# Reordered FFN and scan setup across the engines, partition-major scratch layout for the pair vectors, and a different PSUM pair for the group-end B projection

A Trainium2 kernel in raw Bass, reviewed for correctness before it was run.

## The reference

~~~python
import numpy as np
import jax
import jax.numpy as jnp
def _softmax(x, axis=-1):
    return jax.nn.softmax(x, axis=axis)
def _gelu(x):
    return jax.nn.gelu(x, approximate=True)
def _silu(x):
    return jax.nn.silu(x)
def _sigmoid(x):
    return jax.nn.sigmoid(x)
def _layernorm(x, axis=-1, eps=1e-05):
    m = jnp.mean(x, axis=axis, keepdims=True)
    v = jnp.var(x, axis=axis, keepdims=True)
    return (x - m) / jnp.sqrt(v + eps)
def _scatter_add(tgt, idx, src, axis=0):
    return tgt.at[idx].add(src)
def _segment_sum(src, seg, n):
    return jax.ops.segment_sum(src, seg, n)
kernel_name = 'mk_prb_d1_jaxref_r8_42e1d9'
def setup_inputs(seed: int=0):
    np.random.seed(seed)
    _w = jnp.asarray
    def _L0_attn_setup():
        import jax, jax.numpy as jnp
        import numpy as np
        HID = 512
        NH = 128
        HD = 64
        DIN = NH * HD
        G = 8
        N = 128
        K = 4
        CS = 32
        EPS = 1e-05
        GROUP_SIZE = DIN // G
        CONV_DIM = DIN + 2 * G * N
        PROJ = DIN + CONV_DIM + NH
        def segment_sum(x):
            k = x.shape[-1]
            xe = jnp.broadcast_to(x[..., None], x.shape + (k,))
            xe = jnp.where(jnp.tril(jnp.ones((k, k), bool), -1), xe, 0.0)
            s = jnp.cumsum(xe, axis=-2)
            return jnp.where(jnp.tril(jnp.ones((k, k), bool), 0), s, -jnp.inf)
        key = jax.random.key(seed)
        ks = jax.random.split(key, 9)
        std = 0.02
        return {'hidden_states': jax.random.normal(ks[0], (2, 256, HID), jnp.float32), 'in_proj_w': jax.random.normal(ks[1], (PROJ, HID), jnp.float32) * std, 'conv_w': jax.random.normal(ks[2], (CONV_DIM, 1, K), jnp.float32) * 0.1, 'conv_b': jax.random.normal(ks[3], (CONV_DIM,), jnp.float32) * 0.01, 'dt_bias': jax.random.uniform(ks[4], (NH,), jnp.float32, -4.0, -2.0), 'A_log': jnp.log(jax.random.uniform(ks[5], (NH,), jnp.float32, 1.0, 16.0)), 'D': jnp.ones((NH,), jnp.float32), 'norm_w': jnp.ones((DIN,), jnp.float32), 'out_proj_w': jax.random.normal(ks[8], (HID, DIN), jnp.float32) * std}
    _L0_attn_in = _L0_attn_setup()
    def _L0_ffn_setup():
        import jax, jax.numpy as jnp
        import numpy as np
        GROUP_SIZE = 32
        key = jax.random.key(seed)
        k_x, k_w, k_b, k_se, k_zp = jax.random.split(key, 5)
        B, S, IN_CH, OUT_CH = (4, 256, 512, 512)
        n_groups = IN_CH // GROUP_SIZE
        x = jax.random.normal(k_x, (B, S, IN_CH), dtype=jnp.float32)
        weight = jax.random.normal(k_w, (OUT_CH, IN_CH), dtype=jnp.float32) * 0.02
        bias = jax.random.normal(k_b, (OUT_CH,), dtype=jnp.float32)
        exp = jax.random.randint(k_se, (OUT_CH, n_groups, 1), -10, -6).astype(jnp.float32)
        weight_scale = jnp.exp2(exp)
        weight_zp = jax.random.randint(k_zp, (OUT_CH, n_groups, 1), 0, 16).astype(jnp.float32)
        return {'x': x, 'weight': weight, 'bias': bias, 'weight_scale': weight_scale, 'weight_zp': weight_zp}
    _L0_ffn_in = _L0_ffn_setup()
    _d = {'L0_attn_hidden_states': _L0_attn_in['hidden_states'], 'L0_attn_in_proj_w': _L0_attn_in['in_proj_w'], 'L0_attn_conv_w': _L0_attn_in['conv_w'], 'L0_attn_conv_b': _L0_attn_in['conv_b'], 'L0_attn_dt_bias': _L0_attn_in['dt_bias'], 'L0_attn_A_log': _L0_attn_in['A_log'], 'L0_attn_D': _L0_attn_in['D'], 'L0_attn_norm_w': _L0_attn_in['norm_w'], 'L0_attn_out_proj_w': _L0_attn_in['out_proj_w'], 'L0_ffn_weight': _L0_ffn_in['weight'], 'L0_ffn_bias': _L0_ffn_in['bias'], 'L0_ffn_weight_scale': _L0_ffn_in['weight_scale'], 'L0_ffn_weight_zp': _L0_ffn_in['weight_zp']}
    _x0 = _d['L0_attn_hidden_states']
    _d['L0_attn_hidden_states'] = jax.random.normal(jax.random.fold_in(jax.random.key(seed), 1), (1, 1024, 512), dtype=_x0.dtype)
    del _x0
    return _d
def reference(L0_attn_hidden_states, L0_attn_in_proj_w, L0_attn_conv_w, L0_attn_conv_b, L0_attn_dt_bias, L0_attn_A_log, L0_attn_D, L0_attn_norm_w, L0_attn_out_proj_w, L0_ffn_weight, L0_ffn_bias, L0_ffn_weight_scale, L0_ffn_weight_zp):
    def _L0_attn_ref(hidden_states, in_proj_w, conv_w, conv_b, dt_bias, A_log, D, norm_w, out_proj_w):
        import jax, jax.numpy as jnp
        import numpy as np
        HID = 512
        NH = 128
        HD = 64
        DIN = NH * HD
        G = 8
        N = 128
        K = 4
        CS = 32
        EPS = 1e-05
        GROUP_SIZE = DIN // G
        CONV_DIM = DIN + 2 * G * N
        PROJ = DIN + CONV_DIM + NH
        def segment_sum(x):
            k = x.shape[-1]
            xe = jnp.broadcast_to(x[..., None], x.shape + (k,))
            xe = jnp.where(jnp.tril(jnp.ones((k, k), bool), -1), xe, 0.0)
            s = jnp.cumsum(xe, axis=-2)
            return jnp.where(jnp.tril(jnp.ones((k, k), bool), 0), s, -jnp.inf)
        b, l, _ = hidden_states.shape
        zxbcdt = hidden_states @ in_proj_w.T
        gate = zxbcdt[..., :DIN]
        xBC = zxbcdt[..., DIN:DIN + CONV_DIM]
        dt = zxbcdt[..., DIN + CONV_DIM:]
        conv = jax.lax.conv_general_dilated(jnp.transpose(xBC, (0, 2, 1)), conv_w, (1,), [(K - 1, 0)], feature_group_count=CONV_DIM, dimension_numbers=('NCH', 'OIH', 'NCH'))
        xBC = jax.nn.silu(jnp.transpose(conv + conv_b[None, :, None], (0, 2, 1)))
        x = xBC[..., :DIN].reshape(b, l, NH, HD)
        B = xBC[..., DIN:DIN + G * N].reshape(b, l, G, N)
        C = xBC[..., DIN + G * N:].reshape(b, l, G, N)
        B = jnp.repeat(B, NH // G, axis=2)
        C = jnp.repeat(C, NH // G, axis=2)
        A = -jnp.exp(A_log)
        dt = jax.nn.softplus(dt + dt_bias)
        pad = (CS - l % CS) % CS
        def padl(t):
            return jnp.pad(t, [(0, 0), (0, pad)] + [(0, 0)] * (t.ndim - 2))
        D_res = D[None, None, :, None] * padl(x)
        xs = x * dt[..., None]
        Adt = A[None, None, :] * dt
        nc = (l + pad) // CS
        def chunk(t):
            return padl(t).reshape((b, nc, CS) + t.shape[2:])
        xs, B, C = (chunk(xs), chunk(B), chunk(C))
        Ac = jnp.transpose(chunk(Adt), (0, 3, 1, 2))
        A_cumsum = jnp.cumsum(Ac, axis=-1)
        L = jnp.exp(segment_sum(Ac))
        Gm = jnp.einsum('bcihn,bcjhn->bhcij', C, B)
        Y_diag = jnp.einsum('bhcij,bcjhd->bcihd', Gm * L, xs)
        decay_states = jnp.exp(A_cumsum[..., -1:] - A_cumsum)
        states = jnp.einsum('bckhn,bhck,bckhd->bchdn', B, decay_states, xs)
        A_tail = jnp.pad(A_cumsum[..., -1], ((0, 0), (0, 0), (1, 0)))
        decay_chunk = jnp.exp(segment_sum(A_tail))
        states = jnp.concatenate([jnp.zeros_like(states[:, :1]), states], axis=1)
        new_states = jnp.einsum('bhzc,bchdn->bzhdn', decay_chunk, states)
        states = new_states[:, :-1]
        state_decay = jnp.exp(A_cumsum)
        Y_off = jnp.einsum('bckhn,bchdn,bhck->bckhd', C, states, state_decay)
        y = (Y_diag + Y_off).reshape(b, l + pad, NH, HD) + D_res
        y = y[:, :l].reshape(b, l, DIN)
        y = y * jax.nn.silu(gate)
        yg = y.reshape(b, l, G, GROUP_SIZE)
        var = jnp.mean(yg * yg, axis=-1, keepdims=True)
        y = (yg * jax.lax.rsqrt(var + EPS)).reshape(b, l, DIN) * norm_w
        return y @ out_proj_w.T
    def _L0_ffn_ref(x, weight, bias, weight_scale, weight_zp):
        import jax, jax.numpy as jnp
        import numpy as np
        GROUP_SIZE = 32
        out_ch, in_ch = weight.shape
        w_g = weight.reshape(out_ch, in_ch // GROUP_SIZE, GROUP_SIZE)
        q = jnp.clip(jnp.round(w_g / weight_scale + weight_zp), 0.0, 15.0)
        dq = ((q - weight_zp) * weight_scale).reshape(out_ch, in_ch)
        return jnp.einsum('bsi,oi->bso', x, dq) + bias
    x = L0_attn_hidden_states
    xn = _layernorm(x, axis=-1)
    x = x + _L0_attn_ref(xn, L0_attn_in_proj_w, L0_attn_conv_w, L0_attn_conv_b, L0_attn_dt_bias, L0_attn_A_log, L0_attn_D, L0_attn_norm_w, L0_attn_out_proj_w) + _L0_ffn_ref(xn, L0_ffn_weight, L0_ffn_bias, L0_ffn_weight_scale, L0_ffn_weight_zp)
    return x
_drawn_inputs = setup_inputs
def setup_inputs(seed=0):
    import zlib
    import numpy as np
    out = dict(_drawn_inputs(seed))
    spreads = {'L0_attn_D': (1.0, 0.2), 'L0_attn_norm_w': (1.0, 0.2)}
    factors = {}
    for name, (base, spread) in spreads.items():
        noise = np.random.default_rng([zlib.crc32(name.encode()), seed]).standard_normal(out[name].shape)
        drawn = base * np.exp(spread * noise) if base else spread * noise
        out[name] = jnp.asarray(drawn.astype(out[name].dtype))
    for name, factor in factors.items():
        out[name] = (out[name] * factor).astype(out[name].dtype)
    return out
~~~

## The kernel before

This version passed the check below.

Parts that the change does not touch are left out, as marked.

~~~python
from contextlib import ExitStack
import concourse.bass as bass
from concourse import mybir
P = 128
F32 = mybir.dt.float32
F32R = mybir.dt.float32r
ALU = mybir.AluOpType
ACT = mybir.ActivationFunctionType
SEQ, HID = 1024, 512
HEADS, HEAD_DIM = 128, 64
GROUPS, STATE = 8, 128
INNER = HEADS * HEAD_DIM
GROUP_CH = INNER // GROUPS
CONV_DIM = INNER + 2 * GROUPS * STATE
PROJ = INNER + CONV_DIM + HEADS
TAPS = 4
EPS = 1e-5
QUANT_GROUP, QUANT_MAX = 32, 15.0
KT = HID // P
HALF = 512
CH = P
NCH = SEQ // CH
CPB = HALF // CH
PAIRS = INNER // P
PPG = PAIRS // GROUPS
# ... lines 26 to 28 left out
VEC = 66
NEG_ACS, DT, WD, DEC, DCOL, NCOL = 0, 16, 32, 48, 64, 65
MR = CH // 2
FAR = -1e30
INV_W = HID * HID // QUANT_GROUP // P
START = 2
ROUND = 12582912.0
def mamba_ffn_kernel(nc, x, w_in, conv_par, dt_bias, a_log, d_pairs, norm_w, w_out, w_ffn, b_ffn, q_scale, q_zp, out):
    with ExitStack() as ctx:
        def sb(name, shape, dt=F32):
            return ctx.enter_context(nc.sbuf_tensor(name, shape, dt))
        def sem(name):
            return ctx.enter_context(nc.semaphore(name))
# ... lines 42 to 92 left out
        ps = ctx.enter_context(nc.psum_tensor("ps", [P, 8, HALF], F32))
        ps_a, ps_t, ps_n, ps_y = (ps[:, 2 * i:2 * i + 2, :] for i in range(4))
        def flat(two_banks):
            return two_banks.rearrange("p b n -> p (b n)")
        def ffn_ps(i):
            return ps[:, 4 + i % 4, :]
        fa, ft, fn, fy = flat(ps_a), flat(ps_t), flat(ps_n), flat(ps_y)
        ecs_d = nc.dram_tensor("exp_cumsum", [HEADS, SEQ], F32, kind="Internal").ap()
        acs_d = nc.dram_tensor("acs_parts", [2, HEADS, SEQ], F32, kind="Internal").ap()
        inv_d = nc.dram_tensor("inverse_scales", [HID // QUANT_GROUP, HID], F32, kind="Internal").ap()
        vec_d = nc.dram_tensor("pair_vectors", [PAIRS, P, VEC], F32, kind="Internal").ap()
        x_in = [sem(f"x_in{s}") for s in range(2)]
        par_in, bias_in = sem("par_in"), sem("bias_in")
        scale_in, inv_ready, inv_out = sem("scale_in"), sem("inv_ready"), sem("inv_out")
        ffn_in = [sem(f"ffn_in{kt}") for kt in range(KT)]
        raw_in = [sem(f"raw_in{s}") for s in range(2)]
        cpar_in = [sem(f"cpar_in{s}") for s in range(2)]
        vec_in = [sem(f"vec_in{s}") for s in range(2)]
        row_in, wo_in = sem("row_in"), sem("wo_in")
        scratch_out, out_done = sem("scratch_out"), sem("out_done")
# ... lines 113 to 137 left out
        TURN_AT = 4
        HH = SEQ // P * 2
# ... lines 140 to 145 left out
        def _(sp):
# ... lines 147 to 163 left out
            for h in range(2):
                sp.dma_start(dpar[h * 64:h * 64 + 64, 0, :], d_pairs[h:h + 1, :].to_broadcast([64, PAIRS])).then_inc(par_in, 16)
            sp.dma_start(dpar[:, 1, :], norm_w).then_inc(par_in, 16)
            load_cpar(0, 0)
            load_cpar(1, PAIRS)
# ... lines 169 to 185 left out
            load_ffn(2)
            load_ffn(3)
            load_cpar(0, PAIRS + GROUPS, 1)
            sp.wait_ge(dt_step, 19)
            sp.dma_start(acs_d[0], wo_hi[:, 4 * HID:6 * HID].bitcast(F32)).then_inc(scratch_out, 16)
            sp.dma_start(acs_d[1], wo_lo[:, 4 * HID:6 * HID].bitcast(F32)).then_inc(scratch_out, 16)
            sp.wait_ge(dt_act, 4 + NCH + 2)
            sp.dma_start(ecs_d, zs[:, :]).then_inc(scratch_out, 16)
            sp.wait_ge(vec_kept, 6)
            sp.dma_start(vec_d.rearrange("q p v -> p q v"), tt.rearrange("p (q v) -> p q v", v=VEC)).then_inc(scratch_out, 16)
            sp.wait_ge(scratch_out, 64)
            sp.wait_ge(bias_added, 8)
            with sp.Fori(0, GROUPS) as g:
                with sp.Fori(0, PPG // 2) as pp:
                    for par in range(2):
                        q = g * PPG + pp * 2 + par
                        p = pp * 2 + par
                        load_w(1, q + X0 + 1, slot_no(g, p))
                        load_w(0, q + Z0, slot_no(g, p))
                        load_cpar((1 + par) % 2, (q + 1), conv_no(g, p) - 1)
                        sp.wait_ge(res_added, START + q)
                        sp.dma_start(vec[par][:, :], vec_d.rearrange("q p v -> (q p) v")[bass.ds(q * P, P), :]).then_inc(vec_in[par], 16)
                        sp.wait_ge(wo_hi_ready, START + q)
                        sp.wait_ge(wo_lo_ready, START + q)
                        sp.dma_start(wo_raw[:, :], w_out[bass.ds(q * P, P), :]).then_inc(wo_in, 16)
                        sp.wait_ge(row_spread, START + q * 4)
                        for part in range(2):
                            sp.dma_start(acs_row[MR + 2 * part:MR + 2 * part + 2, :].bitcast(F32),
                                         acs_d[part][bass.ds(q * 2, 2), :]).then_inc(row_in, 16)
                        sp.wait_ge(y_summed, START + q)
                        for h in range(2):
                            sp.dma_start(yoff[h * HEAD_DIM:(h + 1) * HEAD_DIM, CH:],
                                         ecs_d[bass.ds(q * 2 + h, 1), CH:].to_broadcast([HEAD_DIM, SEQ - CH])).then_inc(yoff_in, 16)
                gn = (g + 1) % GROUPS
                load_w(1, gn + C0, slot_no(g, PPG))
# ... lines 221 to 225 left out
            for i in range(8):
                sp.wait_ge(tile_added, START + 8 * (GROUPS - 1) + i + 1)
                sp.dma_start(out.rearrange("(i p) o -> p i o", p=P)[:, i, :], acc[:, i, :]).then_inc(out_done, 16)
            sp.wait_ge(out_done, 8 * 16)
        @block.gpsimd
        def _(pool):
            eng = nc.gpsimd
            eng.memset(ident[:, :], 0.0).then_inc(mask_step, 1)
            eng.memset(mask[:, :], 1.0).then_inc(mask_step, 1)
            eng.memset(ones[:, :], 1.0).then_inc(mask_step, 1)
            eng.memset(quant_bias[:, 0:1], -ROUND).then_inc(mask_step, 1)
            eng.memset(quant_bias[:, 1:2], QUANT_MAX).then_inc(mask_step, 1)
# ... lines 238 to 251 left out
            eng.affine_select(out=c_T[0:MR, 0:P], in_=c_T[0:MR, 0:P], compare_op=ALU.is_ge, fill=0.0, base=1,
                              pattern=[[-1, P]], channel_multiplier=2).then_inc(const_ready, 1)
            def split_lo(slot, no, first=False):
                pool.wait_ge(raw_in[slot], (no + 1) * 16)
                pool.wait_ge(hi_ready[slot], no + 1)
# ... lines 257 to 262 left out
            def quantise(kt):
                w, s, z, inv = ffn_st[kt]
                pool.wait_ge(ffn_in[kt], 13 * 16)
                eng.tensor_tensor(w, w, inv, ALU.mult).then_inc(ffn_quant, 1)
                pool.wait_ge(ffn_quant, kt * 2 + 1)
                eng.tensor_tensor(w, w, z, ALU.add).then_inc(ffn_quant, 1)
            def dequantise(kt):
                w, s, z, inv = ffn_st[kt]
                pool.wait_ge(ffn_round, kt * 4 + 4)
                eng.tensor_tensor(w, w, z, ALU.subtract).then_inc(ffn_deq, 1)
                pool.wait_ge(ffn_deq, kt * 2 + 1)
                eng.tensor_tensor(w, w, s, ALU.mult).then_inc(ffn_deq, 1)
            def ffn_low(kt):
                w = ffn_st[kt][0]
                ks = slice(kt * HID, (kt + 1) * HID)
                pool.wait_ge(ffn_hi, kt + 1)
                pool.wait_ge(ffn_deq, kt * 2 + 2)
                eng.tensor_tensor(wo_lo[:, ks], w, wo_hi[:, ks].bitcast(F32), ALU.subtract).then_inc(ffn_lo, 1)
            quantise(0)
            quantise(1)
            dequantise(0)
            ffn_low(0)
            quantise(2)
            split_lo(0, 1)
            dequantise(1)
            quantise(3)
            split_lo(1, 1)
            ffn_low(1)
            dequantise(2)
            ffn_low(2)
            dequantise(3)
            ffn_low(3)
            pool.wait_ge(ln_step, 30)
            pool.wait_ge(bias_in, 16)
            for i in range(8):
                eng.tensor_tensor(acc[:, i, :], acc[:, i, :], wo_raw[:, :], ALU.add).then_inc(bias_added, 1)
            split_lo(1, 2)
            split_lo(0, 2)
            nc.gpsimd.sem_inc(y_summed, START)
            nc.gpsimd.sem_inc(y_gated, START)
            nc.gpsimd.sem_inc(sq_added, START)
            with pool.Fori(0, GROUPS) as g:
                with pool.Fori(0, PPG // 2) as pp:
                    for par in range(2):
# ... lines 307 to 313 left out
                        pool.wait_ge(res_added, START + q + 2)
                        eng.tensor_tensor(ysum[:, CH:], ysum[:, CH:], yoff[:, CH:], ALU.add).then_inc(y_summed, 1)
                        pool.wait_ge(y_summed, START + q + 1)
                        pool.wait_ge(z_ready, START + q * 2 + 2)
                        eng.tensor_tensor(y, ysum[:, :], zs[:, :], ALU.mult).then_inc(y_gated, 1)
                        pool.wait_ge(y_gated, START + q + 1)
                        pool.wait_ge(sq_added, START + q)
# ... lines 321 to 325 left out
                        pool.wait_ge(sqs_clear, g + 1)
                        eng.tensor_tensor(sqs[:, :], sqs[:, :], ysq[:, :], ALU.add).then_inc(sq_added, 1)
                split_lo(0, slot_no(g, PPG) + 1)
                split_lo(1, slot_no(g, PPG) + 1)
        @block.scalar
        def _(act):
            eng = nc.scalar
            def split_hi(slot, no, first=False):
                act.wait_ge(raw_in[slot], (no + 1) * 16)
                if not first:
                    act.wait_ge(proj[slot], no * 2)
                    act.wait_ge(lo_ready[slot], no)
                eng.activation(w_hi[slot][:, :], w_raw[slot][:, :], ACT.Copy).then_inc(hi_ready[slot], 1)
            def first_tap(dst, src, h, cp):
                eng.activation(dst[:, h * HALF:(h + 1) * HALF], src[:, h * HALF:(h + 1) * HALF], ACT.Identity,
                               bias=cp[:, TAPS:TAPS + 1], scale=cp[:, TAPS - 1:TAPS]).then_inc(tap_first, 1)
            def silu(dst, no, early=0):
                act.wait_ge(taps, (no + 1) * 6 - early)
                eng.activation(dst[:, :], dst[:, :], ACT.Silu).then_inc(conv_done, 1)
            split_hi(0, 0, True)
            split_hi(1, 0, True)
            def round_ffn(kt):
                w = ffn_st[kt][0]
                act.wait_ge(ffn_quant, kt * 2 + 2)
                eng.activation(w, w, ACT.Copy, bias=ROUND).then_inc(ffn_round, 1)
                act.wait_ge(ffn_round, kt * 4 + 1)
                eng.activation(w, w, ACT.Relu, bias=quant_bias[:, 0:1]).then_inc(ffn_round, 1)
                act.wait_ge(ffn_round, kt * 4 + 2)
                eng.activation(w, w, ACT.Relu, bias=quant_bias[:, 1:2], scale=-1.0).then_inc(ffn_round, 1)
                act.wait_ge(ffn_round, kt * 4 + 3)
                eng.activation(w, w, ACT.Copy, bias=QUANT_MAX, scale=-1.0).then_inc(ffn_round, 1)
            def ffn_high(kt):
                act.wait_ge(ffn_deq, kt * 2 + 2)
                eng.activation(wo_hi[:, kt * HID:(kt + 1) * HID], ffn_st[kt][0], ACT.Copy).then_inc(ffn_hi, 1)
            act.wait_ge(mask_step, 5)
            act.wait_ge(ln_step, 18)
            eng.activation(rs[:, 2, :], rs[:, 1, :], ACT.Sqrt).then_inc(ln_root, 1)
            for b in range(8):
                half, kt = divmod(b, KT)
                act.wait_ge(xn_turned, b + 1)
                eng.activation(xn_hi[:, kt, half * HALF:(half + 1) * HALF], ps[:, b, :], ACT.Copy).then_inc(xn_hi_ready, 1)
            round_ffn(0)
            round_ffn(1)
            ffn_high(0)
            split_hi(0, 1)
            act.wait_ge(dt_step, 2)
            eng.activation(te, em[:, 1, :], ACT.Exp, scale=-1.0).then_inc(dt_act, 1)
            act.wait_ge(par_in, 80)
            eng.activation(exp_a[:, :], dtb[:, 1:2], ACT.Exp).then_inc(dt_act, 1)
            act.wait_ge(dt_act, 1)
            eng.activation(yoff[:, :], te, ACT.Ln, bias=1.0).then_inc(dt_act, 1)
            act.wait_ge(dt_act, 3)
            eng.activation(ysq[:, :], yoff[:, :], ACT.Exp, scale=-1.0).then_inc(dt_act, 1)
            split_hi(1, 1)
            ffn_high(1)
            act.wait_ge(cpar_in[0], 16)
            for h in range(2):
                act.wait_ge(proj[1], h + 1)
                first_tap(xT[0], fn, h, cpar[0])
            round_ffn(2)
            act.wait_ge(cpar_in[1], 16)
            for h in range(2):
                act.wait_ge(proj[0], 2 + h + 1)
                first_tap(b_T, fy, h, cpar[1])
            act.wait_ge(dt_step, 17)
            for c in range(NCH):
                eng.activation(xs[:, c, :], em[:, 1, c * CH:(c + 1) * CH], ACT.Exp, scale=-1.0,
                               bias=em[:, 1, c * CH + CH - 1:c * CH + CH]).then_inc(dt_act, 1)
            eng.activation(dec_end[:, :], em[:, 1, CH - 1::CH], ACT.Exp).then_inc(dt_act, 1)
            act.wait_ge(ffn_quant, 4)
            eng.activation(zs[:, :], em[:, 1, :], ACT.Exp).then_inc(dt_act, 1)
            ffn_high(2)
            round_ffn(3)
            ffn_high(3)
            silu(xT[0], 0)
            for h in range(2):
                act.wait_ge(proj[1], 2 + h + 1)
                if h == 0:
                    act.wait_ge(cpar_in[0], 32)
                first_tap(c_T, fa, h, cpar[0])
            silu(b_T, 1)
            silu(c_T, 2)
            split_hi(1, 2)
            split_hi(0, 2)
            act.wait_ge(ffn_done, 8)
            nc.scalar.sem_inc(e_ready, START)
            nc.scalar.sem_inc(z_ready, START)
            nc.scalar.sem_inc(y_hi_ready, START)
            nc.scalar.sem_inc(wo_hi_ready, START)
            with act.Fori(0, GROUPS) as g:
                with act.Fori(0, PPG // 2) as pp:
                    for par in range(2):
# ... lines 418 to 421 left out
                        eng.activation(warm[:, :], ones[:, 0:1], ACT.Exp)
                        act.wait_ge(vec_in[par], (g * (PPG // 2) + pp + 1) * 16)
                        act.wait_ge(ydiag, START + q * 2)
                        def decays(h, half):
# ... lines 426 to 431 left out
                        def tap(half):
                            act.wait_ge(proj[1], slot_no(g, p) * 2 + half + 1)
                            if half == 0:
                                act.wait_ge(cpar_in[(1 + par) % 2], (g * 5 + pp + (3 + par) // 2 + 1) * 16)
                                act.wait_ge(res_added, START + q + 1)
                            first_tap(x_next, fa, half, cp)
# ... lines 438 to 446 left out
                        eng.activation(wo_hi[:, bass.ds(p * HID, HID)], wo_raw[:, :], ACT.Identity,
                                       scale=v[:, NCOL:NCOL + 1]).then_inc(wo_hi_ready, 1)
                        silu(x_next, conv_no(g, p))
                        act.wait_ge(y_gated, START + q)
                        for half in range(2):
                            act.wait_ge(proj[0], slot_no(g, p) * 2 + half + 1)
                            eng.activation(zs[:, half * HALF:(half + 1) * HALF], ft[:, half * HALF:(half + 1) * HALF],
                                           ACT.Silu).then_inc(z_ready, 1)
                        split_hi(0, slot_no(g, p) + 1)
                def y_high(j):
# ... lines 457 to 460 left out
                    src = ys[:, half * 4 * SEQ:(half + 1) * 4 * SEQ].rearrange("p (c t) -> p c t", c=4)[:, :, i * P:(i + 1) * P]
                    eng.activation(y_hi[half][:, :, :], src, ACT.Copy).then_inc(y_hi_ready, 1)
                act.wait_ge(yoff_done, START + g * PPG + PPG)
                act.wait_ge(cpar_in[0], (g * 5 + 7) * 16)
                act.wait_ge(proj[1], slot_no(g, PPG) * 2 + 1)
                first_tap(c_T, fn, 0, cpar[0])
                act.wait_ge(g_done, g * 2 + 2)
                act.wait_ge(cpar_in[1], (g * 5 + 6) * 16)
                act.wait_ge(proj[0], slot_no(g, PPG) * 2 + 1)
                first_tap(b_T, fa, 0, cpar[1])
                y_high(0)
                y_high(1)
                act.wait_ge(proj[0], slot_no(g, PPG) * 2 + 2)
                first_tap(b_T, fa, 1, cpar[1])
                act.wait_ge(proj[1], slot_no(g, PPG) * 2 + 2)
                first_tap(c_T, fn, 1, cpar[0])
                split_hi(0, slot_no(g, PPG) + 1)
                split_hi(1, slot_no(g, PPG) + 1)
                silu(b_T, conv_no(g, PPG) + 1, 3)
                silu(c_T, conv_no(g, PPG) + 1)
                for j in range(2, HH):
                    y_high(j)
                    if j == 3:
                        act.wait_ge(rs_step, g * 6 + 2)
                        eng.activation(rs[:, 2, :], rs[:, 1, :], ACT.Sqrt).then_inc(rs_root, 1)
        @block.vector
        def _(dve):
            eng = nc.vector
            def newton(src, eps, scale, step_sem, root_sem, base, roots):
                def step(ins, k):
                    ins.then_inc(step_sem, 1)
                    dve.wait_ge(step_sem, base + k)
# ... lines 493 to 498 left out
                step(eng.tensor_tensor(rs[:, 4, :], rs[:, 3, :], rs[:, 2, :], ALU.mult), 6)
            def taps_of(dst, src, h, cp, no, at=None):
                at = h if at is None else at
                dve.wait_ge(tap_first, no * 2 + at + 1)
                for k in range(1, TAPS):
                    lo = h * HALF + (k if h == 0 else 0)
                    hi = (h + 1) * HALF
                    eng.scalar_tensor_tensor(out=dst[:, lo:hi], in0=src[:, lo - k:hi - k], scalar=cp[:, TAPS - 1 - k:TAPS - k],
                                             in1=dst[:, lo:hi], op0=ALU.mult, op1=ALU.add).then_inc(taps, 1)
                    if k < TAPS - 1:
                        dve.wait_ge(taps, no * 6 + at * 3 + k)
# ... lines 510 to 524 left out
            for h in range(2):
                one, two = ident[rows, MR + h:MR + h + 1], ident[rows, MR + h + 2:MR + h + 3]
                eng.tensor_tensor(sel[rows, h, :], one.to_broadcast([4, P]), two.to_broadcast([4, P]), ALU.add).then_inc(sel_ready, 1)
                eng.tensor_copy(sel[0:MR, h, :], c_T[0:MR, 0:P]).then_inc(sel_ready, 1)
            eng.tensor_copy(acs_row[0:MR, :], b_T[0:MR, :]).then_inc(sel_ready, 1)
            for b in range(8):
                half, kt = divmod(b, KT)
# ... lines 532 to 534 left out
            dtn = [0]
            def step(ins):
                dtn[0] += 1
                ins.then_inc(dt_step, 1)
# ... lines 539 to 544 left out
            step(eng.scalar_tensor_tensor(out=e1, in0=e0, scalar=-1.0, in1=e0, op0=ALU.mult, op1=ALU.max))
            dve.wait_ge(dt_act, 1)
            step(eng.tensor_scalar(tu, te, 1.0, None, ALU.add))
            step(eng.scalar_tensor_tensor(out=tu, in0=tu, scalar=-1.0, in1=te, op0=ALU.add, op1=ALU.subtract))
            dve.wait_ge(dt_act, 4)
            step(eng.tensor_tensor(tu, tu, ysq[:, :], ALU.mult))
            step(eng.tensor_tensor(ysum[:, :], yoff[:, :], tu, ALU.subtract))
            step(eng.scalar_tensor_tensor(out=dt, in0=e0, scalar=0.0, in1=ysum[:, :], op0=ALU.max, op1=ALU.add))
            step(eng.tensor_scalar(e0, dt, exp_a[:, 0:1], -1.0, ALU.mult, ALU.mult))
            for c in range(NCH):
                cs = slice(c * CH, (c + 1) * CH)
                eng.tensor_tensor_scan(em[:, 1, cs], ones[:, :], em[:, 0, cs], 0.0, ALU.mult, ALU.add).then_inc(dt_step, 1)
            dtn[0] += NCH
            dve.wait_ge(dt_step, dtn[0])
            a_hi, a_lo = wo_hi[:, 4 * HID:6 * HID], wo_lo[:, 4 * HID:6 * HID]
            step(eng.tensor_copy(a_hi, e1))
            step(eng.tensor_tensor(a_lo, e1, a_hi.bitcast(F32), ALU.subtract))
            dve.wait_ge(dt_act, 4 + NCH)
            step(eng.tensor_tensor(tu, te, dt, ALU.mult))
            t3 = tt.rearrange("p (q v) -> p q v", v=VEC)
            eng.tensor_copy(t3[:, :, DCOL], dpar[:, 0, :]).then_inc(vec_kept, 1)
            eng.tensor_copy(t3[:, :, NCOL], dpar[:, 1, :]).then_inc(vec_kept, 1)
            halves = ((xT[0], fn, 0, cpar[0], 0), (xT[0], fn, 1, cpar[0], 0), (b_T, fy, 0, cpar[1], 1), (b_T, fy, 1, cpar[1], 1))
            for half, (kind, scale) in zip(halves, ((NEG_ACS, -1.0), (DT, 1.0), (WD, 1.0), (DEC, 1.0))):
                taps_of(*half)
                dve.wait_ge(vec_turned, kind // 16 + 1)
                eng.tensor_scalar(t3[:, :, kind:kind + 16].rearrange("p q (c h) -> p q c h", h=2),
                                  ft.rearrange("p (c q h) -> p q c h", c=NCH, h=2), scale, None, ALU.mult).then_inc(vec_kept, 1)
            for h in range(2):
                taps_of(c_T, fa, h, cpar[0], 2)
            for i in range(8):
                dve.wait_ge(ffn_done, i + 1)
                dve.wait_ge(bias_added, i + 1)
                eng.tensor_tensor(acc[:, i, :], ffn_ps(i), acc[:, i, :], ALU.add).then_inc(ffn_added, 1)
            def keep_b(n):
                for half in range(2):
                    dve.wait_ge(b_turned, n * 2 + half + 1)
                    eng.tensor_copy(b_nat[:, half * CPB:(half + 1) * CPB, :],
                                    ps_t[:, half, :].rearrange("p (c n) -> p c n", c=CPB)).then_inc(b_kept, 1)
            def keep_g(n):
                for half in range(2):
                    dve.wait_ge(g_done, n * 2 + half + 1)
                    eng.tensor_tensor(g_T[:, half * HALF:(half + 1) * HALF].rearrange("p (c n) -> p c n", c=CPB),
                                      ps_t[:, half, :].rearrange("p (c n) -> p c n", c=CPB),
                                      mask[:, :].unsqueeze(1).to_broadcast([P, CPB, CH]), ALU.mult).then_inc(g_kept, 1)
            keep_b(0)
            keep_g(0)
            eng.memset(sqs[:, :], 0.0).then_inc(sqs_clear, 1)
            nc.vector.sem_inc(yoff_scaled, START)
            nc.vector.sem_inc(y_lo_ready, START)
            nc.vector.sem_inc(wo_lo_ready, START)
            nc.vector.sem_inc(tile_added, START)
            nc.vector.sem_inc(res_added, START + 1)
            with dve.Fori(0, GROUPS) as g:
                with dve.Fori(0, PPG // 2) as pp:
                    for par in range(2):
# ... lines 601 to 603 left out
                        cp, x_next, x_now = cpar[(1 + par) % 2], xT[(par + 1) % 2], xT[par]
                        dve.wait_ge(vec_in[par], (g * (PPG // 2) + pp + 1) * 16)
                        dve.wait_ge(ydiag, START + q * 2)
                        for half in range(2):
# ... lines 608 to 615 left out
                        def scores(h):
                            dve.wait_ge(g_kept, g * 2 + 2)
                            dve.wait_ge(e_ready, START + q * 4 + 2 * h + 2)
                            eng.scalar_tensor_tensor(out=em[:, h, :], in0=em[:, h, :], scalar=1.0, in1=g_T[:, :],
                                                     op0=ALU.min, op1=ALU.mult).then_inc(m_ready, 1)
                        taps_of(x_next, fa, 0, cp, conv_no(g, p))
                        scores(0)
                        dve.wait_ge(yoff_done, START + q)
                        dve.wait_ge(states_ready, q * 2 + 1)
                        eng.tensor_copy(st[:, 0, :], fn[:, 0:CH]).then_inc(s_step, 1)
                        for c in range(1, NCH - 1):
                            if c == CPB:
                                dve.wait_ge(states_ready, q * 2 + 2)
                            for h in range(2):
                                hs = slice(h * HEAD_DIM, (h + 1) * HEAD_DIM)
                                dve.wait_ge(s_step, q * 13 + (1 if c == 1 else 2 * (c - 1) + h))
                                eng.scalar_tensor_tensor(out=st[:, c, hs], in0=st[:, c - 1, hs],
                                                         scalar=v[:, DEC + 2 * c + h:DEC + 2 * c + h + 1],
                                                         in1=fn[:, c * CH + h * HEAD_DIM:c * CH + (h + 1) * HEAD_DIM],
                                                         op0=ALU.mult, op1=ALU.add).then_inc(s_step, 1)
                        taps_of(x_next, fa, 1, cp, conv_no(g, p))
                        scores(1)
                        dve.wait_ge(wo_hi_ready, START + q + 1)
                        ws = bass.ds(p * HID, HID)
                        eng.scalar_tensor_tensor(out=wo_lo[:, ws], in0=wo_raw[:, :], scalar=v[:, NCOL:NCOL + 1],
                                                 in1=wo_hi[:, ws].bitcast(F32), op0=ALU.mult, op1=ALU.subtract).then_inc(wo_lo_ready, 1)
                        dve.wait_ge(yoff_done, START + q + 1)
                        dve.wait_ge(yoff_in, (q + 1) * 32)
                        eng.tensor_tensor(yoff[:, CH:], fn[:, CH:], yoff[:, CH:], ALU.mult).then_inc(yoff_scaled, 1)
                        dve.wait_ge(ydiag, START + q * 2 + 2)
                        dve.wait_ge(y_gated, START + q)
                        eng.scalar_tensor_tensor(out=ysum[:, :], in0=x_now[:, :], scalar=v[:, DCOL:DCOL + 1], in1=fy,
                                                 op0=ALU.mult, op1=ALU.add).then_inc(res_added, 1)
                taps_of(c_T, fn, 0, cpar[0], conv_no(g, PPG))
                taps_of(b_T, fa, 0, cpar[1], conv_no(g, PPG), 1)
                def y_low(j):
                    i, half = divmod(j, 2)
                    dve.wait_ge(y_gated, START + g * PPG + PPG)
                    dve.wait_ge(y_hi_ready, START + g * HH + j + 1)
                    dve.wait_ge(y_used, START + g * HH + max(j - 1, 0))
                    src = ys[:, half * 4 * SEQ:(half + 1) * 4 * SEQ].rearrange("p (c t) -> p c t", c=4)[:, :, i * P:(i + 1) * P]
                    eng.tensor_tensor(y_lo[half][:, :, :], src, y_hi[half][:, :, :].bitcast(F32), ALU.subtract).then_inc(y_lo_ready, 1)
                y_low(0)
                taps_of(b_T, fa, 1, cpar[1], conv_no(g, PPG), 2)
                y_low(1)
                taps_of(c_T, fn, 1, cpar[0], conv_no(g, PPG), 3)
                for j in range(2, HH):
                    i, half = divmod(j, 2)
                    y_low(j)
                    if j == 3:
                        dve.wait_ge(sq_done, g + 1)
                        newton(ps_y[:, 0, 0:8], EPS, 1.0 / GROUP_CH, rs_step, rs_root, g * 6, g + 1)
                        eng.memset(sqs[:, :], 0.0).then_inc(sqs_clear, 1)
                    if j >= 3 and half == 1:
                        for t in ([6, 7] if j == HH - 1 else [i - 1]):
                            dve.wait_ge(y_used, START + g * HH + 2 * t + 2)
                            eng.scalar_tensor_tensor(out=acc[:, t, :], in0=ps_a[:, t % 2, :], scalar=rs[:, 4, t:t + 1],
                                                     in1=acc[:, t, :], op0=ALU.mult, op1=ALU.add).then_inc(tile_added, 1)
                    if j == 2 * TURN_AT + 1:
                        keep_b(g + 1)
# ... lines 676 to 678 left out
        def _(pe):
            eng = nc.tensor
            def project(dst, slot, no, halves=(0, 1), kts=range(KT)):
                if 0 in kts:
                    pe.wait_ge(hi_ready[slot], no + 1)
                    pe.wait_ge(lo_ready[slot], no + 1)
                for h in halves:
# ... lines 686 to 689 left out
                    if KT - 1 in kts:
                        ins.then_inc(proj[slot], 1)
            def turn_b(n):
                for half in range(2):
                    for k in range(CPB):
# ... lines 695 to 720 left out
            def ffn_tile(i):
                if i == 0:
                    pe.wait_ge(ffn_lo, KT)
                    pe.wait_ge(taps, 6)
                if i == 2:
                    pe.wait_ge(taps, 12)
                if i >= 4:
                    pe.wait_ge(ffn_added, i - 3)
                n = 0
                for kt in range(KT):
                    ks = slice(kt * HID, (kt + 1) * HID)
                    for a, w in ((xn_hi, wo_hi), (xn_hi, wo_lo), (xn_lo, wo_hi)):
                        ins = eng.matmul(ffn_ps(i), a[:, kt, i * P:(i + 1) * P], w[:, ks], start=(n == 0), stop=(n == 3 * KT - 1))
                        n += 1
                ins.then_inc(ffn_done, 1)
            def turn_table(kind):
                pe.wait_ge(dt_step, 19 if kind == 2 else 16)
                if kind:
                    pe.wait_ge(vec_kept, 2 + kind)
                if kind == 3:
                    pe.wait_ge(dt_act, 4 + NCH + 1)
                for c in range(NCH):
                    dst = ft[:, c * P:(c + 1) * P]
# ... lines 744 to 746 left out
                    else:
                        ins = eng.matmul(dst, dec_end[:, c:c + 1].to_broadcast([P, P]), ident[:, :], start=True, stop=True)
                ins.then_inc(vec_turned, 1)
            turn_table(0)
            turn_table(1)
            for i in range(8):
                ffn_tile(i)
                if i < 2:
                    turn_table(2 + i)
            pe.wait_ge(vec_kept, 6)
            pe.wait_ge(conv_done, 3)
            turn_b(0)
            scores_bc(0)
            pe.wait_ge(ffn_added, 8)
            pe.wait_ge(sel_ready, 5)
            nc.tensor.sem_inc(ydiag, START)
            nc.tensor.sem_inc(yoff_done, START)
            nc.tensor.sem_inc(y_used, START)
            nc.tensor.sem_inc(row_spread, START)
            with pe.Fori(0, GROUPS) as g:
                with pe.Fori(0, PPG // 2) as pp:
                    for par in range(2):
                        q = g * PPG + pp * 2 + par
                        p = pp * 2 + par
                        x_now = xT[par]
                        pe.wait_ge(conv_done, conv_no(g, p))
                        pe.wait_ge(b_kept, g * 2 + 2)
                        pe.wait_ge(g_kept, g * 2 + 2)
                        for half in range(2):
                            pe.wait_ge(z_ready, START + q * 2 - 1 + half)
                            for k in range(CPB):
                                c = half * CPB + k
                                ins = eng.transpose(ps_t[:, half, k * P:(k + 1) * P], x_now[:, c * CH:(c + 1) * CH], ident[:, :])
                            ins.then_inc(x_turned, 1)
                        pe.wait_ge(taps, conv_no(g, p) * 6)
                        pe.wait_ge(tile_added, START + g * 8 - 1)
                        project(ps_a, 1, slot_no(g, p), (0,))
# ... lines 784 to 818 left out
                        for c in range(1, NCH):
                            ins = eng.matmul(fn[:, c * CH:(c + 1) * CH], st[:, c - 1, :], c_T[:, c * CH:(c + 1) * CH],
                                             start=True, stop=True)
                        ins.then_inc(yoff_done, 1)
                        pe.wait_ge(e_ready, START + q * 4 + 4)
                        project(ps_t, 0, slot_no(g, p), (1,))
                        scores_x(1)
                pe.wait_ge(yoff_scaled, START + g * PPG + PPG)
                project(ps_n, 1, slot_no(g, PPG), (0,))
                pe.wait_ge(taps, conv_no(g, PPG) * 6)
                project(ps_a, 0, slot_no(g, PPG))
                project(ps_n, 1, slot_no(g, PPG), (1,))
                pe.wait_ge(taps, conv_no(g, PPG) * 6 + 9)
                pe.wait_ge(wo_lo_ready, START + g * PPG + PPG)
                for i in range(8):
                    if i == 1:
                        pe.wait_ge(sq_added, START + g * PPG + PPG)
                        pe.wait_ge(res_added, START + g * PPG + PPG + 1)
                        for t in range(8):
                            ins = eng.matmul(ps_y[:, 0, t:t + 1], sqs[:, t * P:(t + 1) * P], ones[:, 0:1], start=True, stop=True)
                        ins.then_inc(sq_done, 1)
                    if i >= 2:
                        pe.wait_ge(tile_added, START + g * 8 + i - 1)
                    if i == TURN_AT:
                        pe.wait_ge(conv_done, conv_no(g, PPG) + 2)
                        pe.wait_ge(z_ready, START + (g * PPG + PPG) * 2)
                        turn_b(g + 1)
                    if i == TURN_AT + 1:
                        scores_bc(g + 1)
                    n = 0
                    for half in range(2):
                        pe.wait_ge(y_lo_ready, START + g * HH + 2 * i + half + 1)
                        for k in range(4):
                            ws = slice((half * 4 + k) * HID, (half * 4 + k + 1) * HID)
                            for a, w in ((y_hi, wo_hi), (y_hi, wo_lo), (y_lo, wo_hi)):
# ... lines 854 to 856 left out
def kernel(**inputs):
# ... lines 858 to 882 left out
    args = [nc.dram_tensor(k, v.shape, _mybir.dt.from_np(v.dtype), kind="ExternalInput").ap() for k, v in arrays.items()]
    shape = a["attn_hidden_states"].shape
    out = nc.dram_tensor("out_dram", (shape[0] * shape[1], shape[2]), _mybir.dt.float32, kind="ExternalOutput").ap()
# ... lines 886 to 889 left out
~~~

## The change

The change shortens the setup phase and the tail of each group. Pair vectors go to DRAM as one contiguous row per partition, so the store is a plain copy and each load takes 66 columns. FFN quantisation, weight splits, table turns and the first B transposes are interleaved so that engines wait less, and activation tables are warmed early. At group end the next B projection uses `ps_t` instead of `ps_a`, so the output projection can start without waiting for all of B's convolution taps.

~~~diff
--- before.py
+++ after.py
@@ -99,9 +99,9 @@
         fa, ft, fn, fy = flat(ps_a), flat(ps_t), flat(ps_n), flat(ps_y)
         ecs_d = nc.dram_tensor("exp_cumsum", [HEADS, SEQ], F32, kind="Internal").ap()
         acs_d = nc.dram_tensor("acs_parts", [2, HEADS, SEQ], F32, kind="Internal").ap()
         inv_d = nc.dram_tensor("inverse_scales", [HID // QUANT_GROUP, HID], F32, kind="Internal").ap()
-        vec_d = nc.dram_tensor("pair_vectors", [PAIRS, P, VEC], F32, kind="Internal").ap()
+        vec_d = nc.dram_tensor("pair_vectors", [P, PAIRS * VEC], F32, kind="Internal").ap()
         x_in = [sem(f"x_in{s}") for s in range(2)]
         par_in, bias_in = sem("par_in"), sem("bias_in")
         scale_in, inv_ready, inv_out = sem("scale_in"), sem("inv_ready"), sem("inv_out")
         ffn_in = [sem(f"ffn_in{kt}") for kt in range(KT)]
@@ -191,21 +191,21 @@
             sp.dma_start(acs_d[1], wo_lo[:, 4 * HID:6 * HID].bitcast(F32)).then_inc(scratch_out, 16)
             sp.wait_ge(dt_act, 4 + NCH + 2)
             sp.dma_start(ecs_d, zs[:, :]).then_inc(scratch_out, 16)
             sp.wait_ge(vec_kept, 6)
-            sp.dma_start(vec_d.rearrange("q p v -> p q v"), tt.rearrange("p (q v) -> p q v", v=VEC)).then_inc(scratch_out, 16)
-            sp.wait_ge(scratch_out, 64)
-            sp.wait_ge(bias_added, 8)
+            sp.dma_start(vec_d, tt).then_inc(scratch_out, 16)
             with sp.Fori(0, GROUPS) as g:
                 with sp.Fori(0, PPG // 2) as pp:
                     for par in range(2):
                         q = g * PPG + pp * 2 + par
                         p = pp * 2 + par
                         load_w(1, q + X0 + 1, slot_no(g, p))
                         load_w(0, q + Z0, slot_no(g, p))
                         load_cpar((1 + par) % 2, (q + 1), conv_no(g, p) - 1)
+                        sp.wait_ge(scratch_out, 64)
                         sp.wait_ge(res_added, START + q)
-                        sp.dma_start(vec[par][:, :], vec_d.rearrange("q p v -> (q p) v")[bass.ds(q * P, P), :]).then_inc(vec_in[par], 16)
+                        sp.dma_start(vec[par][:, :], vec_d[:, bass.ds(q * VEC, VEC)]).then_inc(vec_in[par], 16)
+                        sp.wait_ge(bias_added, 8)
                         sp.wait_ge(wo_hi_ready, START + q)
                         sp.wait_ge(wo_lo_ready, START + q)
                         sp.dma_start(wo_raw[:, :], w_out[bass.ds(q * P, P), :]).then_inc(wo_in, 16)
                         sp.wait_ge(row_spread, START + q * 4)
@@ -280,18 +280,18 @@
                 eng.tensor_tensor(wo_lo[:, ks], w, wo_hi[:, ks].bitcast(F32), ALU.subtract).then_inc(ffn_lo, 1)
             quantise(0)
             quantise(1)
             dequantise(0)
+            split_lo(0, 1)
             ffn_low(0)
             quantise(2)
-            split_lo(0, 1)
             dequantise(1)
             quantise(3)
             split_lo(1, 1)
             ffn_low(1)
             dequantise(2)
+            dequantise(3)
             ffn_low(2)
-            dequantise(3)
             ffn_low(3)
             pool.wait_ge(ln_step, 30)
             pool.wait_ge(bias_in, 16)
             for i in range(8):
@@ -357,18 +357,20 @@
             def ffn_high(kt):
                 act.wait_ge(ffn_deq, kt * 2 + 2)
                 eng.activation(wo_hi[:, kt * HID:(kt + 1) * HID], ffn_st[kt][0], ACT.Copy).then_inc(ffn_hi, 1)
             act.wait_ge(mask_step, 5)
+            eng.activation(warm[:, :], ones[:, 0:1], ACT.Sqrt)
             act.wait_ge(ln_step, 18)
             eng.activation(rs[:, 2, :], rs[:, 1, :], ACT.Sqrt).then_inc(ln_root, 1)
             for b in range(8):
                 half, kt = divmod(b, KT)
                 act.wait_ge(xn_turned, b + 1)
                 eng.activation(xn_hi[:, kt, half * HALF:(half + 1) * HALF], ps[:, b, :], ACT.Copy).then_inc(xn_hi_ready, 1)
             round_ffn(0)
+            eng.activation(warm[:, :], ones[:, 0:1], ACT.Exp)
+            split_hi(0, 1)
             round_ffn(1)
             ffn_high(0)
-            split_hi(0, 1)
             act.wait_ge(dt_step, 2)
             eng.activation(te, em[:, 1, :], ACT.Exp, scale=-1.0).then_inc(dt_act, 1)
             act.wait_ge(par_in, 80)
             eng.activation(exp_a[:, :], dtb[:, 1:2], ACT.Exp).then_inc(dt_act, 1)
@@ -382,22 +384,21 @@
             for h in range(2):
                 act.wait_ge(proj[1], h + 1)
                 first_tap(xT[0], fn, h, cpar[0])
             round_ffn(2)
+            round_ffn(3)
+            ffn_high(2)
             act.wait_ge(cpar_in[1], 16)
             for h in range(2):
                 act.wait_ge(proj[0], 2 + h + 1)
                 first_tap(b_T, fy, h, cpar[1])
+            ffn_high(3)
             act.wait_ge(dt_step, 17)
             for c in range(NCH):
                 eng.activation(xs[:, c, :], em[:, 1, c * CH:(c + 1) * CH], ACT.Exp, scale=-1.0,
                                bias=em[:, 1, c * CH + CH - 1:c * CH + CH]).then_inc(dt_act, 1)
             eng.activation(dec_end[:, :], em[:, 1, CH - 1::CH], ACT.Exp).then_inc(dt_act, 1)
-            act.wait_ge(ffn_quant, 4)
             eng.activation(zs[:, :], em[:, 1, :], ACT.Exp).then_inc(dt_act, 1)
-            ffn_high(2)
-            round_ffn(3)
-            ffn_high(3)
             silu(xT[0], 0)
             for h in range(2):
                 act.wait_ge(proj[1], 2 + h + 1)
                 if h == 0:
@@ -466,13 +467,13 @@
                 first_tap(c_T, fn, 0, cpar[0])
                 act.wait_ge(g_done, g * 2 + 2)
                 act.wait_ge(cpar_in[1], (g * 5 + 6) * 16)
                 act.wait_ge(proj[0], slot_no(g, PPG) * 2 + 1)
-                first_tap(b_T, fa, 0, cpar[1])
+                first_tap(b_T, ft, 0, cpar[1])
                 y_high(0)
                 y_high(1)
                 act.wait_ge(proj[0], slot_no(g, PPG) * 2 + 2)
-                first_tap(b_T, fa, 1, cpar[1])
+                first_tap(b_T, ft, 1, cpar[1])
                 act.wait_ge(proj[1], slot_no(g, PPG) * 2 + 2)
                 first_tap(c_T, fn, 1, cpar[0])
                 split_hi(0, slot_no(g, PPG) + 1)
                 split_hi(1, slot_no(g, PPG) + 1)
@@ -558,25 +559,8 @@
             dve.wait_ge(dt_step, dtn[0])
             a_hi, a_lo = wo_hi[:, 4 * HID:6 * HID], wo_lo[:, 4 * HID:6 * HID]
             step(eng.tensor_copy(a_hi, e1))
             step(eng.tensor_tensor(a_lo, e1, a_hi.bitcast(F32), ALU.subtract))
-            dve.wait_ge(dt_act, 4 + NCH)
-            step(eng.tensor_tensor(tu, te, dt, ALU.mult))
-            t3 = tt.rearrange("p (q v) -> p q v", v=VEC)
-            eng.tensor_copy(t3[:, :, DCOL], dpar[:, 0, :]).then_inc(vec_kept, 1)
-            eng.tensor_copy(t3[:, :, NCOL], dpar[:, 1, :]).then_inc(vec_kept, 1)
-            halves = ((xT[0], fn, 0, cpar[0], 0), (xT[0], fn, 1, cpar[0], 0), (b_T, fy, 0, cpar[1], 1), (b_T, fy, 1, cpar[1], 1))
-            for half, (kind, scale) in zip(halves, ((NEG_ACS, -1.0), (DT, 1.0), (WD, 1.0), (DEC, 1.0))):
-                taps_of(*half)
-                dve.wait_ge(vec_turned, kind // 16 + 1)
-                eng.tensor_scalar(t3[:, :, kind:kind + 16].rearrange("p q (c h) -> p q c h", h=2),
-                                  ft.rearrange("p (c q h) -> p q c h", c=NCH, h=2), scale, None, ALU.mult).then_inc(vec_kept, 1)
-            for h in range(2):
-                taps_of(c_T, fa, h, cpar[0], 2)
-            for i in range(8):
-                dve.wait_ge(ffn_done, i + 1)
-                dve.wait_ge(bias_added, i + 1)
-                eng.tensor_tensor(acc[:, i, :], ffn_ps(i), acc[:, i, :], ALU.add).then_inc(ffn_added, 1)
             def keep_b(n):
                 for half in range(2):
                     dve.wait_ge(b_turned, n * 2 + half + 1)
                     eng.tensor_copy(b_nat[:, half * CPB:(half + 1) * CPB, :],
@@ -586,10 +570,38 @@
                     dve.wait_ge(g_done, n * 2 + half + 1)
                     eng.tensor_tensor(g_T[:, half * HALF:(half + 1) * HALF].rearrange("p (c n) -> p c n", c=CPB),
                                       ps_t[:, half, :].rearrange("p (c n) -> p c n", c=CPB),
                                       mask[:, :].unsqueeze(1).to_broadcast([P, CPB, CH]), ALU.mult).then_inc(g_kept, 1)
-            keep_b(0)
-            keep_g(0)
+            t3 = tt.rearrange("p (q v) -> p q v", v=VEC)
+            eng.tensor_copy(t3[:, :, DCOL], dpar[:, 0, :]).then_inc(vec_kept, 1)
+            eng.tensor_copy(t3[:, :, NCOL], dpar[:, 1, :]).then_inc(vec_kept, 1)
+            def keep(kind, scale=1.0):
+                dve.wait_ge(vec_turned, kind // 16 + 1)
+                eng.tensor_scalar(t3[:, :, kind:kind + 16].rearrange("p q (c h) -> p q c h", h=2),
+                                  ft.rearrange("p (c q h) -> p q c h", c=NCH, h=2), scale, None, ALU.mult).then_inc(vec_kept, 1)
+            def add_ffn(i):
+                dve.wait_ge(ffn_done, i + 1)
+                dve.wait_ge(bias_added, i + 1)
+                eng.tensor_tensor(acc[:, i, :], ffn_ps(i), acc[:, i, :], ALU.add).then_inc(ffn_added, 1)
+            for h in range(2):
+                taps_of(xT[0], fn, h, cpar[0], 0)
+            keep(NEG_ACS, -1.0)
+            dve.wait_ge(dt_act, 4 + NCH)
+            step(eng.tensor_tensor(tu, te, dt, ALU.mult))
+            keep(DT)
+            taps_of(b_T, fy, 0, cpar[1], 1)
+            keep(WD)
+            taps_of(b_T, fy, 1, cpar[1], 1)
+            keep(DEC)
+            taps_of(c_T, fa, 0, cpar[0], 2)
+            add_ffn(0)
+            taps_of(c_T, fa, 1, cpar[0], 2)
+            for i in range(1, 8):
+                add_ffn(i)
+                if i == 4:
+                    keep_b(0)
+                if i == 5:
+                    keep_g(0)
             eng.memset(sqs[:, :], 0.0).then_inc(sqs_clear, 1)
             nc.vector.sem_inc(yoff_scaled, START)
             nc.vector.sem_inc(y_lo_ready, START)
             nc.vector.sem_inc(wo_lo_ready, START)
@@ -646,18 +658,18 @@
                         dve.wait_ge(y_gated, START + q)
                         eng.scalar_tensor_tensor(out=ysum[:, :], in0=x_now[:, :], scalar=v[:, DCOL:DCOL + 1], in1=fy,
                                                  op0=ALU.mult, op1=ALU.add).then_inc(res_added, 1)
                 taps_of(c_T, fn, 0, cpar[0], conv_no(g, PPG))
-                taps_of(b_T, fa, 0, cpar[1], conv_no(g, PPG), 1)
+                taps_of(b_T, ft, 0, cpar[1], conv_no(g, PPG), 1)
                 def y_low(j):
                     i, half = divmod(j, 2)
                     dve.wait_ge(y_gated, START + g * PPG + PPG)
                     dve.wait_ge(y_hi_ready, START + g * HH + j + 1)
                     dve.wait_ge(y_used, START + g * HH + max(j - 1, 0))
                     src = ys[:, half * 4 * SEQ:(half + 1) * 4 * SEQ].rearrange("p (c t) -> p c t", c=4)[:, :, i * P:(i + 1) * P]
                     eng.tensor_tensor(y_lo[half][:, :, :], src, y_hi[half][:, :, :].bitcast(F32), ALU.subtract).then_inc(y_lo_ready, 1)
                 y_low(0)
-                taps_of(b_T, fa, 1, cpar[1], conv_no(g, PPG), 2)
+                taps_of(b_T, ft, 1, cpar[1], conv_no(g, PPG), 2)
                 y_low(1)
                 taps_of(c_T, fn, 1, cpar[0], conv_no(g, PPG), 3)
                 for j in range(2, HH):
                     i, half = divmod(j, 2)
@@ -752,12 +764,14 @@
             for i in range(8):
                 ffn_tile(i)
                 if i < 2:
                     turn_table(2 + i)
-            pe.wait_ge(vec_kept, 6)
-            pe.wait_ge(conv_done, 3)
-            turn_b(0)
-            scores_bc(0)
+                if i == 5:
+                    pe.wait_ge(vec_kept, 6)
+                    pe.wait_ge(conv_done, 3)
+                    turn_b(0)
+                if i == 6:
+                    scores_bc(0)
             pe.wait_ge(ffn_added, 8)
             pe.wait_ge(sel_ready, 5)
             nc.tensor.sem_inc(ydiag, START)
             nc.tensor.sem_inc(yoff_done, START)
@@ -824,12 +838,12 @@
                         project(ps_t, 0, slot_no(g, p), (1,))
                         scores_x(1)
                 pe.wait_ge(yoff_scaled, START + g * PPG + PPG)
                 project(ps_n, 1, slot_no(g, PPG), (0,))
+                pe.wait_ge(z_ready, START + (g * PPG + PPG) * 2)
+                project(ps_t, 0, slot_no(g, PPG))
+                project(ps_n, 1, slot_no(g, PPG), (1,))
                 pe.wait_ge(taps, conv_no(g, PPG) * 6)
-                project(ps_a, 0, slot_no(g, PPG))
-                project(ps_n, 1, slot_no(g, PPG), (1,))
-                pe.wait_ge(taps, conv_no(g, PPG) * 6 + 9)
                 pe.wait_ge(wo_lo_ready, START + g * PPG + PPG)
                 for i in range(8):
                     if i == 1:
                         pe.wait_ge(sq_added, START + g * PPG + PPG)
@@ -840,9 +854,8 @@
                     if i >= 2:
                         pe.wait_ge(tile_added, START + g * 8 + i - 1)
                     if i == TURN_AT:
                         pe.wait_ge(conv_done, conv_no(g, PPG) + 2)
-                        pe.wait_ge(z_ready, START + (g * PPG + PPG) * 2)
                         turn_b(g + 1)
                     if i == TURN_AT + 1:
                         scores_bc(g + 1)
                     n = 0
~~~

## The check

The check is the build for the chip, then a run in the instruction-level simulator with its race detector on. The run must end, and the outputs must be finite and agree with the reference within bounds. The ways it can end:

A. it passes
B. a data race: two accesses to the same memory (SBUF, PSUM or DRAM) that nothing orders, a PSUM bank conflict among them
C. a semaphore race: a wait that different increments can meet, or an increment or clear that is not ordered with a wait and can change what the wait sees
D. deadlock or hang: instructions wait on each other for ever, whether the build finds the cycle, the simulator stops, or the run times out
E. NaN or inf turns up in an output or on the way
F. wrong values: finite, but they differ from the reference by more than the check allows
G. a read of memory that was never written or still holds another tile's data, or an access out of bounds
H. the build refuses the kernel: no space, an operand or instruction that the hardware rules do not allow, or a check of the builder such as low-precision accumulation
I. the chip stops the program with an error

## The review, before the run

**Group end, `ps_t` (banks 2 and 3).** This is the largest new reuse.
- The last reader before the new `project(ps_t, 0, slot_no(g, PPG))` is ScalarE's Silu of `ft`. It increments `z_ready` twice per pair on top of START.
- After q = 8g+7 the count is START + 2(8g+8), exactly the new wait `START + (g * PPG + PPG) * 2`. The decay reads come earlier in the same ScalarE stream.
- New readers are `first_tap(b_T, ft, ...)`, held by `proj[0]`, and `taps_of(b_T, ft, ...)`, held by `tap_first`.
- ScalarE may read bank 3 for half 1 while VectorE reads bank 2 for half 0. Half 1 of the taps also reads the tail of bank 2, but only after `tap_first` at=2. No two engines share a bank, which is what the Trainium skill's PSUM page requires.
- The next writer is `turn_b(g + 1)`, behind `conv_done, conv_no(g, PPG) + 2`. The second Silu there needs all 12 tap increments, so every `ft` read has ended. Dropping the later `z_ready` wait loses nothing.

**Group end, `ps_a`.** The output tiles still wait `taps, conv_no(g, PPG) * 6`, which covers the last x taps on `fa`. The removed `+ 9` wait protected B in `fa`, and B is no longer there.

**Tap order.** It stays c0, b0, b1, c1 on both engines, so `at` = 0..3 matches `no*2+at+1`.

**Setup cycles.**
- GpSimd's `split_lo(0, 1)` needs `split_hi(0, 1)`. That now follows `round_ffn(0)` and needs only `proj[0]` ≥ 2, `lo_ready[0]` ≥ 1 and the raw load.
- `ffn_low(0)` needs `ffn_high(0)`, after `round_ffn(1)`. That needs `ffn_quant` 4, already produced.
- `round_ffn(3)` needs `ffn_quant` 8, and `quantise(3)` precedes every GpSimd wait on `ffn_hi` 2 or later. `ffn_high(3)` needs `ffn_deq` 8. `dequantise(3)` now precedes `ffn_low(2)` and needs `ffn_round` 16 from the earlier `round_ffn(3)`. No cycle.
- `dt_act` 12 now comes after `ffn_high(3)`. VectorE reaches that wait only after `a_lo` (dt_step 18), and ScalarE needs just 17.
- `tu` is still step 19, which both SP and `turn_table(2)` wait for.
- `vec_kept` runs 2 copies, NEG, DT, WD, DEC = 1..6, matching `2 + kind` and 6.

**FFN tiles with B work between them.**
- `ffn_tile(4)` needs `ffn_added` 1, which `add_ffn(0)` supplies before the last c taps.
- `turn_b(0)` follows tile 5 and needs `ffn_added` 2, `vec_kept` 6 and `conv_done` 3. None of these depends on `keep_b(0)`.
- `keep_b(0)` after `add_ffn(4)` needs only tile 5 and the turn. `scores_bc(0)` after tile 6 needs `ffn_added` 3. `keep_g(0)` follows `add_ffn(5)`. Tile 7 needs `ffn_added` 4. The chain advances.
- Tiles use banks 4–7 and B uses 2–3.

**Scratch and SP.**
- `vec_d` is [128, 4224]. Pair q loads columns 66q to 66q+65, the last ending at 4224. All 66 columns of each pair are written before `vec_kept` 6.
- Four stores give `scratch_out` 64, so the wait means all have landed. It precedes every read of `vec_d`, `acs_d` and `ecs_d`.
- `bias_added` 8 still precedes the `wo_raw` load.
- Weight and tap-parameter loads now run before `scratch_out`. Their counts still fit: cpar[1] needs `conv_done` 2 in the first pair.

**Reads and aliases.**
- `dpar` is read earlier, but VectorE has passed `dt_act` 4, and ScalarE waited `par_in, 80` before that.
- The removed `ffn_quant, 4` wait is implied by `round_ffn(3)`, so `zs` is safe.
- `warm` is written only by ScalarE and never read in the shown code.

**Least trusted place.** The DCOL/NCOL copies and `keep(NEG_ACS, -1.0)` now write `tt` before the `dt_act` 12 wait. If `tt` shared bytes with the kt 0 FFN staging, the old wait would have covered it by accident. Even then, the old order left kt 3 and most of kt 2 unordered against `tt`, so overlap with only kt 0 would be an odd layout. `tt` has the size for `ys`, and no explicit FFN wait guarded it, as one did for `zs`. A separate placement is the likelier reading.

**Numerics.** The same operations on the same operands; only order and placement change.

A 75%, B 10%, C 2%, D 6%, E 1%, F 2%, G 2%, H 1%, I 1%

Forecast: A

## The result

The version passed the check.

## Which parts matter

Each of these was run through the same check:

- the change without its part at lines 103 to 207 (from `vec_d = nc.dram_tensor("pair_vectors", [PAIRS, P, VEC], F32, kind="Int`) of the kernel before: passed the check
- the change without its part at lines 562 to 650 (from `dve.wait_ge(dt_act, 4 + NCH)`) of the kernel before: deadlocked ("DeadlockException: Deadlock detected! / simulate(): machine quiescent with 40 timeline(s) still parked — deadlock: /   core 0 I-1380: parked on SemWait { wait: SyncWait { sync_type: semaphore, id: 139, ant_name: Some("ffn_done"), wait_mode: sem_ge_imm, wait_value: Some(8), wait_reg: None }, receive_overhead_ns: 11 }")
- the change without its part at lines 659 to 844 (from `taps_of(b_T, fa, 1, cpar[1], conv_no(g, PPG), 2)`) of the kernel before: passed the check

## Why

**Setup: the first B transposes between the FFN tiles.** This is the place the runs pin down best.

TensorE's new order is `ffn_tile(5)`, `turn_b(0)`, `ffn_tile(6)`, `scores_bc(0)`, `ffn_tile(7)`. VectorE's new order is `add_ffn(4)`, `keep_b(0)`, `add_ffn(5)`, `keep_g(0)`, `add_ffn(6)`, `add_ffn(7)`.

By `pe.wait_ge(ffn_added, i - 3)`, tiles 5, 6 and 7 need 2, 3 and 4 additions. VectorE has made five before it stops for `b_turned` in `keep_b(0)`. So tile 5 and the turn can run, then tile 6, then the scores.

The run without lines 562 to 650 put the old VectorE order against the new TensorE order, and it deadlocked.
- On VectorE the eighth addition, which waits `ffn_done` 8, stood before `keep_b(0)`.
- On TensorE `scores_bc(0)` stands before `ffn_tile(7)`, the tile that makes `ffn_done` 8.
- VectorE therefore waited for tile 7, while TensorE waited, before tile 7, for the copy out of `ps_t`.

The tool shows a wait for `ffn_done` of 8. It does not name the engine, and ScalarE's `act.wait_ge(ffn_done, 8)` would park too. The body of `scores_bc` is left out, so its wait on `b_kept` is inferred.

The opposite slip fails as well, by count (not run). With `keep_b(0)` after `add_ffn(0)`, tile 5 lacks its second addition, and the turn that VectorE waits for stands behind tile 5.

The run without lines 659 to 844 restored the old TensorE order under the new VectorE order and passed. Five additions are enough for tiles 5 to 7, after which the turn follows.

**Group end: B in `ps_t`.**
- TensorE overwrites the last gate only after `pe.wait_ge(z_ready, START + (g * PPG + PPG) * 2)`, which counts both Silu reads of every pair so far. Without that wait the order would rest on `hi_ready[0]` alone: the `split_hi(0, ...)` that releases this projection follows those Silu reads in ScalarE's stream (not run).
- The next writer, `turn_b(g + 1)`, waits `conv_done, conv_no(g, PPG) + 2`. B's Silu comes after B's taps on `ft`.
- The output tiles reuse `ps_a` after `taps, conv_no(g, PPG) * 6`. The old `+ 9` covered B's taps on `fa`, which no longer exist.

**What the values do not show.** In the run without lines 659 to 844, TensorE went back to `project(ps_a, 0, slot_no(g, PPG))` and VectorE's half-1 taps went back to `fa`. ScalarE's `first_tap(b_T, ft, ...)` and VectorE's half-0 taps still read `ft`.

By the printed code, B for groups 1 to 7 then mixed the last pair's gate projection with the real B. That run passed. The value check therefore did not notice a wrong B there, and the full version's pass says little about B's values after the first group. Their correctness rests on all readers and the writer naming `ps_t` or `ft`. A likely reason is that `D` times x dominates, since `conv_w` is scaled by 0.1 and `dt_bias` lies between -4 and -2. That was not measured.

**Scratch vectors.** Pair q loads columns 66q to 66q+65 of a row of 64 × 66 = 4224. `sp.wait_ge(scratch_out, 64)` is the total of all four stores and precedes each scratch read. The run that kept the old layout passed too, so this part is independent of the rest.

**FFN staging.** `round_ffn(3)` needs `ffn_quant` 8. `quantise(3)` comes before GpSimd's `ffn_low(1)`, `ffn_low(2)` and `ffn_low(3)`, so that wait closes no cycle with them. No run isolates these moves on GpSimd and ScalarE.

The placement of `tt` is left out. The full run only shows that no race was reported on it.

## On a chip

A pass in the simulator does not show that the new order is faster on a chip, and nothing shown measures that. The Trainium skill's PSUM page says that two engines on one bank and quadrant at once raise an error on the chip; here ScalarE on half 1 of `ft` and VectorE on half 0 sit in banks 3 and 2, which rests on the code. The value tolerance also stays open: by the code, a partial version with a wrong B passed.

## The review in hindsight

The forecast was right. The step that decided it was the count under "FFN tiles with B work between them": tiles 5, 6 and 7 need 2, 3 and 4 additions, and `keep_b(0)` "needs only tile 5 and the turn". The deadlock of the version without the VectorE part shows that this was the place where the two orders have to match.

The group-end check was also complete as to order: the `z_ready` count, the `conv_done` wait before `turn_b(g + 1)`, and the removed `+ 9`. It named the new readers on both engines, and that agreement matters because in one run the value check did not catch a mismatch.

The place it trusted least, the earlier writes to `tt`, raised no report in the full run. The layout behind it is left out, so giving it some doubt was fair.

## What to carry to other kernels

When work is moved between tiles on one engine, lay the producer's and the consumer's new orders side by side and count each wait. Here the TensorE move without the VectorE move deadlocked, while the VectorE move without the TensorE move ran to the end. When a buffer changes its PSUM banks, list every writer and reader by name and match them by reading, because a passing comparison may not be sensitive to that value.
